# A change to a kernel

A Trainium2 kernel in Tile. Each change is traced through the code before it is run; then its result is given, and at the end why.

## The inputs

The reference program's inputs, by name, type and shape:

~~~text
x: float32 [8, 512, 2048]
ctx_4096: float32 [8, 512, 2048]
mask_Bx1x4096_ff1: float32 [8, 1, 2048]
g_xattn: float32 [1]
g_ffn: float32 [1]
L0_xattn_Wq: float32 [256, 512]
L0_xattn_bq: float32 [256]
L0_xattn_Wk: float32 [256, 512]
L0_xattn_bk: float32 [256]
L0_xattn_Wv: float32 [256, 512]
L0_xattn_bv: float32 [256]
L0_xattn_Wo: float32 [512, 256]
L0_xattn_bo: float32 [512]
L0_ffn_router_weight: float32 [64, 2048]
L0_ffn_router_bias: float32 [64]
L0_ffn_expert_bias: float32 [64, 2048]
~~~

## The kernel

This version passes the check below.

~~~python
import math
from contextlib import ExitStack
import concourse.bass as bass
import concourse.tile as tile
from concourse import mybir
from concourse.masks import make_identity
from concourse._compat import with_exitstack
F32 = mybir.dt.float32
BF16 = mybir.dt.bfloat16
AF = mybir.ActivationFunctionType
ALU = mybir.AluOpType
AX = mybir.AxisListType
PSUM = bass.MemoryType.PSUM
P = 128
EPS = 1e-5
NEG = -1e9
def bf16_terms(value, n):
    import ml_dtypes
    terms = []
    for _ in range(n):
        t = float(ml_dtypes.bfloat16(value))
        terms.append(t)
        value -= t
    assert value == 0.0
    return terms
@with_exitstack
def flamingo_gated_kernel(
    ctx: ExitStack,
    tc: tile.TileContext,
    x: bass.AP,
    c: bass.AP,
    masks: bass.AP,
    g_xattn: bass.AP,
    g_ffn: bass.AP,
    wqT: bass.AP,
    bq: bass.AP,
    wkT: bass.AP,
    bk: bass.AP,
    wvT: bass.AP,
    bv: bass.AP,
    woT: bass.AP,
    bo: bass.AP,
    rwT: bass.AP,
    rb: bass.AP,
    eb: bass.AP,
    out: bass.AP,
):
    nc = tc.nc
    B, D, S = x.shape
    DK = wqT.shape[1]
    E = eb.shape[0]
    H = 8
    DH = DK // H
    W = P
    NM = D // P
    NE = DK // P
    HR = P // DH
    CW = 512
    NCH = S // CW
    NPP = 2
    HW = NPP * W
    NH = CW // HW
    NK = S // P
    KC = CW // P
    NC = B * NCH
    NG = NC * NH
    SPB = NCH * NH
    SW = 512
    scale = 1.0 / math.sqrt(DH)
    const = ctx.enter_context(tc.tile_pool(name="const", bufs=1))
    work = ctx.enter_context(tc.tile_pool(name="work", bufs=2))
    small = ctx.enter_context(tc.tile_pool(name="small", bufs=2))
    ps_sc = ctx.enter_context(tc.tile_pool(name="ps_sc", bufs=1, space=PSUM))
    ps_tr = ctx.enter_context(tc.tile_pool(name="ps_tr", bufs=2, space=PSUM))
    ps_mm = ctx.enter_context(tc.tile_pool(name="ps_mm", bufs=2, space=PSUM))
    ctx.enter_context(tc.manual_schedule())
    def columns(ch):
        return slice((ch % NCH) * CW, (ch % NCH + 1) * CW)
    def rows_of(t, b, cs):
        return t[b, :, cs].rearrange("(m p) s -> p m s", p=P)
    raw, xn, cxs, mks, xr = {}, {}, {}, {}, {}
    def load_raw(b, i):
        m, j = i // (S // SW), i % (S // SW)
        t = work.tile([P, SW], F32, tag="raw", name=f"raw_{b}_{i}")
        nc.sync.dma_start(t, x[b, m * P : (m + 1) * P, j * SW : (j + 1) * SW])
        raw[b, i] = t
    def load_xn(ch):
        t = work.tile([P, NM, CW], F32, tag="xn", name=f"xn_{ch}")
        nc.sync.dma_start(t, rows_of(x, ch // NCH, columns(ch)))
        xn[ch] = t
    def load_cx(ch, h, queue=nc.sync, tag="cx"):
        t = work.tile([P, NM, HW], F32, tag=tag, name=f"cx_{ch}_{h}")
        s0 = (ch % NCH) * CW + h * HW
        queue.dma_start(t, rows_of(c, ch // NCH, slice(s0, s0 + HW)))
        cxs[ch, h] = t
    def load_mask(ch):
        t = work.tile([P, CW], F32, tag="mk", name=f"mk_{ch}", bufs=4)
        nc.sync.dma_start(t, masks[ch // NCH, :, columns(ch)].to_broadcast([P, CW]))
        mks[ch] = t
    def load_xr(ch, queue=nc.sync):
        t = work.tile([P, NM, CW], F32, tag="xr", name=f"xr_{ch}", bufs=6)
        queue.dma_start(t, rows_of(x, ch // NCH, columns(ch)))
        xr[ch] = t
    wv_sb = const.tile([P, NM, DK], F32, name="wv_sb")
    wq_sb = const.tile([P, NM, DK], F32, name="wq_sb")
    wk_sb = const.tile([P, NM, DK], F32, name="wk_sb")
    wo_sb = const.tile([P, NE, D], F32, name="wo_sb")
    rw_sb = const.tile([P, NK, E], F32, name="rw_sb")
    eb_sb = const.tile([2 * E, S], F32, name="eb_sb")
    bv_sb = const.tile([P, DK], F32, name="bv_sb")
    rb_sb = const.tile([P, E], F32, name="rb_sb")
    bq_sb = const.tile([P, NE], F32, name="bq_sb")
    bk_sb = const.tile([P, NE], F32, name="bk_sb")
    bo_sb = const.tile([P, NM], F32, name="bo_sb")
    gates = const.tile([P, 2], F32, name="gates")
    for j in range(NCH):
        xr[j] = work.tile([P, NM, CW], F32, tag="xr", name=f"xr_{j}", bufs=6)
    def load_first_x(m):
        for j in range(NCH):
            queue_ = nc.scalar if j >= NCH // 2 and m < NM - 1 else nc.sync
            queue_.dma_start(xr[j][:, m, :], x[0, m * P : (m + 1) * P, columns(j)])
    nc.sync.dma_start(wv_sb, wvT.rearrange("(m p) e -> p m e", p=P))
    load_cx(0, 0, nc.scalar)
    load_first_x(0)
    load_cx(0, 1)
    load_cx(1, 0, tag="o")
    nc.sync.dma_start(wq_sb, wqT.rearrange("(m p) e -> p m e", p=P))
    nc.scalar.dma_start(wk_sb, wkT.rearrange("(m p) e -> p m e", p=P))
    load_first_x(1)
    def load_rest():
        load_first_x(2)
        load_first_x(3)
        load_mask(0)
        nc.sync.dma_start(bv_sb, bv.partition_broadcast(P))
        with nc.allow_non_contiguous_dma(reason="short bias vectors onto partitions"):
            nc.sync.dma_start(bq_sb, bq.rearrange("(t p) -> p t", p=P))
            nc.sync.dma_start(bk_sb, bk.rearrange("(t p) -> p t", p=P))
            nc.sync.dma_start(bo_sb, bo.rearrange("(t p) -> p t", p=P))
        nc.sync.dma_start(gates[:, 0:1], g_xattn.partition_broadcast(P))
        nc.sync.dma_start(gates[:, 1:2], g_ffn.partition_broadcast(P))
        nc.sync.dma_start(rb_sb, rb.partition_broadcast(P))
        load_mask(1)
    def load_later_weights():
        nc.sync.dma_start(wo_sb, woT.rearrange("(t p) d -> p t d", p=P))
        nc.sync.dma_start(rw_sb, rwT.rearrange("(k p) e -> p k e", p=P))
        for i in range(2):
            nc.sync.dma_start(eb_sb[i * E : (i + 1) * E, :], eb)
    ident = const.tile([P, P], F32, name="ident")
    make_identity(nc, ident)
    ident2 = const.tile([P, E], F32, name="ident2")
    for i in range(2):
        nc.vector.tensor_copy(
            ident2[i * E : (i + 1) * E, :], ident[i * E : (i + 1) * E, i * E : (i + 1) * E]
        )
    ones = const.tile([P, P], F32, name="ones")
    nc.vector.memset(ones, 1.0 / S)
    negw = const.tile([P, P], BF16, name="negw")
    nc.vector.memset(negw, 0.0)
    terms = bf16_terms(NEG, 3)
    for r in range(HR):
        for i in reversed(range(3)):
            nc.vector.memset(negw[r * DH : r * DH + i + 1, :], terms[i])
    d1, d2 = slice(0, NM // 2), slice(NM // 2, NM)
    ws = [const.tile([P, NM // 2, DK], F32, name=f"ws{i}") for i in (1, 2, 4)]
    ws1, ws2, ws4 = ws
    w11, w12, w21, w22 = wk_sb[:, d1, :], wk_sb[:, d2, :], wq_sb[:, d1, :], wq_sb[:, d2, :]
    def weight_sums():
        nc.vector.tensor_tensor(ws1, w21, w22, ALU.add)
        nc.vector.tensor_tensor(ws2, ws1, w11, ALU.subtract)
        nc.vector.tensor_tensor(ws4, w12, ws2, ALU.subtract)
    def weight_sums_in_place():
        nc.vector.tensor_tensor(w21, w11, w21, ALU.subtract)
        nc.scalar.activation(w22, w22, AF.Copy, scale=-1.0)
    half = const.tile([P, NM], F32, name="half")
    nc.vector.memset(half, -0.5)
    tgates = const.tile([P, 2], F32, name="tgates")
    rwsum = const.tile([P, E], F32, name="rwsum")
    spare = const.tile([P, 1], F32, name="spare")
    def table_of_exps():
        nc.scalar.activation(spare, half[:, 0:1], AF.Exp)
    st1, ln1, st2, lns, nmrs = {}, {}, {}, {}, {}
    def aggregate(st, n, name, m0=0, m1=NM):
        if name not in lns:
            lns[name] = (
                small.tile([P, NM, 2], F32, tag="mv", name=f"mv{name}", bufs=4),
                small.tile([P, NM], F32, tag="var", name=f"v{name}"),
                small.tile([P, NM], F32, tag="rstd", name=f"rs{name}", bufs=4),
                small.tile([P, NM], F32, tag="newton", name=f"y{name}"),
                small.tile([P, NM], F32, tag="nmean", name=f"nmean{name}", bufs=4),
            )
        mv, v, r, y, nmean = lns[name]
        ms = slice(m0, m1)
        for m in range(m0, m1):
            nc.vector.bn_aggr(mv[:, m, :], st[:, m, :n, :])
        e = nc.gpsimd
        e.tensor_scalar(v[:, ms], mv[:, ms, 1], EPS, None, ALU.add)
        e.tensor_tensor(r[:, ms], v[:, ms], half[:, ms], ALU.pow)
        e.tensor_tensor(y[:, ms], r[:, ms], r[:, ms], ALU.mult)
        e.tensor_tensor(y[:, ms], y[:, ms], v[:, ms], ALU.mult)
        e.tensor_scalar(y[:, ms], y[:, ms], -0.5, 1.5, ALU.mult, ALU.add)
        e.tensor_tensor(r[:, ms], r[:, ms], y[:, ms], ALU.mult)
        e.tensor_scalar(nmean[:, ms], mv[:, ms, 0], -1.0, None, ALU.mult)
        if m1 == NM:
            del lns[name]
        return nmean, r
    def statistics(b, m, piece, x_):
        if b not in st1:
            st1[b] = small.tile([P, NM, S // 512, 6], F32, tag="st1", name=f"st1_{b}")
        nc.vector.bn_stats(st1[b][:, m, piece, :], x_)
    def stats_x(b, i):
        per = S // SW
        m, j = i // per, i % per
        t = raw.pop((b, i))
        for k in range(SW // 512):
            statistics(b, m, j * (SW // 512) + k, t[:, k * 512 : (k + 1) * 512])
    def shares_of_mean(b, ms=slice(0, NM)):
        if b not in nmrs:
            nmrs[b] = small.tile([P, NM], F32, tag="nmr", name=f"nmr_{b}")
        nmean, rs = ln1[b]
        nc.gpsimd.tensor_tensor(nmrs[b][:, ms], nmean[:, ms], rs[:, ms], ALU.mult)
    def norm(ch, ms=range(NM)):
        b = ch // NCH
        source = xr[ch] if ch < NCH else xn[ch]
        if ch not in xn:
            xn[ch] = work.tile([P, NM, CW], F32, tag="xn", name=f"xn_{ch}")
        for m in ms:
            nc.scalar.activation(
                xn[ch][:, m, :], source[:, m, :], AF.Identity,
                bias=nmrs[b][:, m : m + 1], scale=ln1[b][1][:, m : m + 1],
            )
    xts = {}
    c1, c2 = slice(0, CW // 2), slice(CW // 2, CW)
    def sums_of_x(ch, k):
        b11, b12 = xn[ch][:, d1, c1], xn[ch][:, d1, c2]
        b21, b22 = xn[ch][:, d2, c1], xn[ch][:, d2, c2]
        if k == 0:
            xts[ch] = work.tile([P, 3, NM // 2, CW // 2], F32, tag="xt", name=f"xt_{ch}", bufs=1)
        t2, t3, t4 = (xts[ch][:, i, :, :] for i in range(3))
        if k == 0:
            nc.gpsimd.tensor_tensor(t3, b22, b12, ALU.subtract)
        elif k == 1:
            nc.gpsimd.tensor_tensor(t2, t3, b11, ALU.add)
        else:
            nc.gpsimd.tensor_tensor(b12, b12, b11, ALU.subtract)
            nc.gpsimd.tensor_tensor(t4, t2, b21, ALU.subtract)
    qss, kss, vTs, m01s, mnegs = {}, {}, {}, {}, {}
    def mask(ch):
        m01 = work.tile([P, CW], F32, tag="m01", name=f"m01_{ch}", bufs=1)
        nc.vector.tensor_scalar(m01, mks[ch], 0.0, scale, ALU.is_gt, ALU.mult)
        mneg = work.tile([P, CW], BF16, tag="mneg", name=f"mneg_{ch}")
        nc.vector.tensor_scalar(mneg, m01, 0.0, None, ALU.is_equal)
        m01s[ch], mnegs[ch] = m01, mneg
    def new_queries_and_keys(ch):
        qss[ch] = work.tile([P, NE, CW], F32, tag="qs", name=f"qs_{ch}")
        kss[ch] = work.tile([P, NE, CW], F32, tag="ks", name=f"ks_{ch}")
    late = []
    def product(shape, name, r=None):
        if late:
            late.append(late.pop(0))
            r = late[0]
        if r is not None:
            return ps_sc.tile(shape, F32, tag=f"sc{r}", name=name)
        return ps_mm.tile(shape, F32, tag="mm", name=name)
    def first_queries_and_keys():
        parts = [(w, e, product([P, CW], f"pf_{i}_{e}", NE * i + e))
                 for i, w in enumerate((wq_sb, wk_sb)) for e in range(NE)]
        for m in range(NM):
            for i, (w, e, pt) in enumerate(parts):
                nc.tensor.matmul(
                    pt, w[:, m, e * P : (e + 1) * P], xn[0][:, m, :],
                    start=(m == 0), stop=(m == NM - 1),
                )
                if m < NM - 1:
                    continue
                if i < NE:
                    nc.scalar.activation(
                        qss[0][:, e, :], pt, AF.Identity, bias=bq_sb[:, e : e + 1]
                    )
                else:
                    nc.vector.scalar_tensor_tensor(
                        kss[0][:, e, :], pt, bk_sb[:, e : e + 1], m01s[0], ALU.add, ALU.mult
                    )
            yield
    def queries_and_keys(ch, e, between):
        es = slice(e * P, (e + 1) * P)
        x_, t_ = xn[ch], xts[ch]
        q, k = qss[ch][:, e, :], kss[ch][:, e, :]
        bq_, bk_ = bq_sb[:, e : e + 1], bk_sb[:, e : e + 1]
        s1, s5, u2, u4 = (
            work.tile([P, CW // 2], F32, tag=t, name=f"{t}_{ch}_{e}", bufs=1)
            for t in ("s1", "s5", "u2", "u4")
        )
        banks = [product([P, 2, CW // 2], f"qk_{ch}_{e}_0")]
        def block(i, w_, xb):
            out_ = banks[i // 2][:, i % 2, :]
            for j in range(NM // 2):
                nc.tensor.matmul(
                    out_, w_[:, j, es], xb[:, j, :], start=(j == 0), stop=(j == NM // 2 - 1)
                )
            return out_
        p1 = block(0, w11, x_[:, d1, c1])
        p6 = block(1, ws2, t_[:, 0, :, :])
        nc.vector.tensor_copy(s1, p1)
        nc.vector.tensor_tensor(u2, p6, s1, ALU.add)
        banks.append(product([P, 2, CW // 2], f"qk_{ch}_{e}_1"))
        p2 = block(2, w12, x_[:, d2, c1])
        p5 = block(3, ws1, x_[:, d1, c2])
        nc.vector.scalar_tensor_tensor(k[:, c1], p2, bk_, s1, ALU.add, ALU.add)
        nc.vector.tensor_copy(s5, p5)
        nc.gpsimd.tensor_tensor(u4, u2, s5, ALU.add)
        between(0)
        banks.append(product([P, 2, CW // 2], f"qk_{ch}_{e}_2"))
        p7 = block(4, w21, t_[:, 1, :, :])
        p3 = block(5, ws4, x_[:, d2, c2])
        u3 = work.tile([P, CW // 2], F32, tag="s1", name=f"u3_{ch}_{e}", bufs=1)
        nc.vector.scalar_tensor_tensor(u3, p7, bq_, u2, ALU.add, ALU.add)
        nc.gpsimd.tensor_tensor(q[:, c2], u3, s5, ALU.add)
        nc.vector.scalar_tensor_tensor(k[:, c2], p3, bk_, u4, ALU.add, ALU.add)
        between(1)
        banks.append(product([P, 2, CW // 2], f"qk_{ch}_{e}_3"))
        p4 = block(6, w22, t_[:, 2, :, :])
        nc.vector.tensor_tensor(q[:, c1], p4, u3, ALU.add)
        nc.vector.tensor_tensor(k, k, m01s[ch], ALU.mult)
    pvs = {}
    def values(ch, h, i, r=None):
        if (ch, h) not in pvs:
            pvs[ch, h] = product([P, NPP, DK], f"pv_{ch}_{h}", r)
        cx, pv = cxs[ch, h], pvs[ch, h]
        for m in range(NM):
            nc.tensor.matmul(
                pv[:, i, :], cx[:, m, i * W : (i + 1) * W], wv_sb[:, m, :],
                start=(m == 0), stop=(m == NM - 1),
            )
    def values_out(ch, h):
        pv = pvs.pop((ch, h))
        del cxs[ch, h]
        vT = work.tile([P, NPP, DK], F32, tag="vT", name=f"vT_{ch}_{h}", bufs=4)
        nc.vector.tensor_tensor(vT, pv, bv_sb[:, None, :].to_broadcast([P, NPP, DK]), ALU.add)
        vTs[ch, h] = vT
    pairs = {}
    def scores(g):
        ch, h = g // NH, g % NH
        sc = [ps_sc.tile([P, NPP, NE, W], F32, tag=f"sc{r}", name=f"sc_{g}_{r}") for r in range(HR)]
        rows = [slice(r * DH, (r + 1) * DH) for r in range(HR)]
        bias = mnegs[ch][:, h * HW : (h + 1) * HW].rearrange("p (a w) -> p a w", w=W)
        for r in range(HR):
            nc.tensor.matmul(
                sc[r], negw[rows[r], :],
                bias[rows[r], :, None, :].to_broadcast([DH, NPP, NE, W]),
                start=True, stop=False,
            )
        for i in range(NPP):
            ws = slice(h * HW + i * W, h * HW + (i + 1) * W)
            for e in range(NE):
                for r in range(HR):
                    nc.tensor.matmul(
                        sc[r][:, i, e, :], qss[ch][rows[r], e, ws], kss[ch][rows[r], e, ws],
                        start=False, stop=(i == NPP - 1 and e == NE - 1),
                    )
        nmx = small.tile([P, HR, NPP, NE], F32, tag="nmx", name=f"nmx_{g}")
        at = [work.tile([P, H, W], F32, tag="at", name=f"at_{g}_{i}", bufs=4) for i in range(NPP)]
        rsum = small.tile([P, NPP, H], F32, tag="rsum", name=f"rsum_{g}")
        pairs[g] = {"sc": sc, "nmx": nmx, "at": at, "rsum": rsum, "atT": {}}
    def maxima(g, rs):
        p = pairs[g]
        for r in rs:
            nc.vector.tensor_reduce(p["nmx"][:, r, :, :], p["sc"][r], AX.X, ALU.max, negate=True)
    def exps(g, q):
        p = pairs[g]
        i = q // 2
        for r in (2 * (q % 2), 2 * (q % 2) + 1):
            for e in range(NE):
                h = e * HR + r
                nc.scalar.activation(
                    p["at"][i][:, h, :], p["sc"][r][:, i, e, :], AF.Exp,
                    bias=p["nmx"][:, r, i, e : e + 1], accum_out=p["rsum"][:, i, h : h + 1],
                )
    def divide(g, i, engine=None):
        p = pairs[g]
        rs = p["rsum"][:, i, :]
        nc.vector.reciprocal(rs, rs)
        (engine or nc.gpsimd).tensor_tensor(
            p["at"][i], p["at"][i], rs[:, :, None].to_broadcast([P, H, W]), ALU.mult
        )
    os_ = {}
    def turn(g, k):
        p = pairs[g]
        i, e = k // NE, k % NE
        if e == 0:
            p["atT"][i] = work.tile([P, H, W], F32, tag="atT", name=f"atT_{g}_{i}")
        pt = ps_tr.tile([P, HR, W], F32, tag="tr", name=f"pt_{g}_{k}")
        for r in range(HR):
            nc.tensor.transpose(pt[:, r, :], p["at"][i][:, e * HR + r, :], ident)
        p["pt"] = pt
    def turned(g, k):
        p = pairs[g]
        i, e = k // NE, k % NE
        nc.scalar.copy(p["atT"][i][:, e * HR : (e + 1) * HR, :], p.pop("pt"))
    def weigh(g):
        p = pairs[g]
        ch, hf = g // NH, g % NH
        if late:
            pa = product([P, NE, NPP, W], f"pa_{g}")
        else:
            pa = ps_tr.tile([P, NE, NPP, W], F32, tag="tr", name=f"pa_{g}")
        for i in range(NPP):
            for h in range(H):
                e, r = h // HR, h % HR
                nc.tensor.matmul(
                    pa[r * DH : (r + 1) * DH, e, i, :], vTs[ch, hf][:, i, h * DH : (h + 1) * DH],
                    p["atT"][i][:, h, :], start=True, stop=True,
                )
        p["pa"] = pa
    def weighed(g):
        ch, hf = g // NH, g % NH
        if hf == 0:
            os_[ch] = work.tile([P, NE, CW], F32, tag="o", name=f"o_{ch}")
        nc.scalar.copy(
            os_[ch][:, :, hf * HW : (hf + 1) * HW],
            pairs[g]["pa"].rearrange("p e i w -> p e (i w)"),
        )
        del pairs[g], vTs[ch, hf]
    x1T, lgT, pos, pls = {}, {}, {}, {}
    whole = slice(0, CW)
    halves = [slice(i * HW, (i + 1) * HW) for i in range(NH)]
    def gelu(ch, cs=whole):
        o = os_[ch][:, :, cs]
        nc.scalar.activation(o, o, AF.Gelu)
    def attend(ch, m, cs=whole, r=None, engine=None, tag=("x1T", 4)):
        po = product([P, CW], f"po_{ch}_{m}_{cs.start}", r)
        for e in range(NE):
            nc.tensor.matmul(
                po[:, cs], wo_sb[:, e, m * P : (m + 1) * P], os_[ch][:, e, cs],
                start=(e == 0), stop=(e == NE - 1),
            )
        xc = xr[ch][:, m, cs]
        t = work.tile([P, CW], F32, tag=tag[0], name=f"t_{ch}_{m}_{cs.start}", bufs=tag[1])
        nc.vector.scalar_tensor_tensor(
            t[:, cs], po[:, cs], bo_sb[:, m : m + 1], mks[ch][:, cs], ALU.add, ALU.mult
        )
        (engine or nc.gpsimd).tensor_tensor(xc, t[:, cs], xc, ALU.add)
    st2n = {}
    def statistics2(ch, m, cs=whole):
        b = ch // NCH
        if b not in st2:
            st2[b] = small.tile([P, NM, NCH + 1, 6], F32, tag="st2", name=f"st2_{b}")
        n = st2n.get((b, m), 0)
        st2n[b, m] = n + 1
        nc.vector.bn_stats(st2[b][:, m, n, :], xr[ch][:, m, cs])
    def turn_x(ch, k, engine=None):
        px = ps_tr.tile([P, NM, P], F32, tag="tr", name=f"px_{ch}_{k}")
        for m in range(NM):
            nc.tensor.transpose(px[:, m, :], xr[ch][:, m, k * P : (k + 1) * P], ident)
        t = work.tile([P, NM, P], F32, tag="x1T", name=f"x1T_{ch}_{k}", bufs=4)
        if engine is nc.vector:
            nc.vector.tensor_copy(t, px)
        else:
            nc.scalar.copy(t, px)
        x1T[ch, k] = t
    def logits(ch, ms=slice(0, NM)):
        pl = product([P, D], f"pl_{ch}_{ms.start}")
        for k in range(KC):
            rows = slice((k % 2) * E, (k % 2 + 1) * E)
            nc.tensor.matmul(
                pl[rows, ms.start * P : ms.stop * P], rw_sb[:, (ch % NCH) * KC + k, :],
                x1T[ch, k][:, ms, :].rearrange("p m d -> p (m d)"),
                start=(k < 2), stop=(k >= KC - 2),
            )
        if ms.stop == NM:
            for k in range(KC):
                del x1T[ch, k]
        pls[ch] = pl
    def logits_out(ch, ms=slice(0, NM)):
        b = ch // NCH
        ds = slice(ms.start * P, ms.stop * P)
        pl = pls.pop(ch)[:, ds]
        if ch % NCH == 0:
            lgT[b] = work.tile([P, D], F32, tag="lgT", name=f"lgT_{b}", bufs=1)
            nc.vector.tensor_copy(lgT[b], pl)
        else:
            nc.vector.tensor_tensor(lgT[b][:, ds], pl, lgT[b][:, ds], ALU.add)
    experts = {}
    def gather(b, ms=range(NM)):
        t = experts[b]
        if 0 in ms:
            t["pg"] = ps_tr.tile([P, NM, E], F32, tag="tr", name=f"pg_{b}")
            t["lg"] = small.tile([P, NM, E], F32, tag="lg", name=f"lg_{b}", bufs=1)
        for m in ms:
            nc.tensor.matmul(
                t["pg"][:, m, :], lgT[b][:, m * P : (m + 1) * P], ident2, start=True, stop=True
            )
    def gathered(b):
        t = experts[b]
        nc.scalar.copy(t["lg"], t["pg"])
        t["pg"] = t["lg"]
    def choose(b):
        t = experts[b]
        lg, rs = t["lg"], t["rs"]
        for m in range(NM):
            nc.vector.scalar_tensor_tensor(
                lg[:, m, :], t["pg"][:, m, :], rs[:, m : m + 1], rb_sb, ALU.mult, ALU.add
            )
        nm = small.tile([P, NM], F32, tag="nm", name=f"nm_{b}")
        nc.vector.tensor_reduce(nm, lg, AX.X, ALU.max, negate=True)
        es = small.tile([P, NM], F32, tag="es", name=f"es_{b}")
        t.update(es=es, nm=nm)
    def choose_exps(b):
        t = experts[b]
        lg, es, nm = t["lg"], t["es"], t["nm"]
        for m in range(NM):
            nc.scalar.activation(
                lg[:, m, :], lg[:, m, :], AF.Exp, bias=nm[:, m : m + 1],
                accum_out=es[:, m : m + 1],
            )
    def select(b):
        t = experts[b]
        lg, es = t["lg"], t["es"]
        nc.vector.reciprocal(es, es)
        nc.vector.tensor_tensor(lg, lg, es[:, :, None].to_broadcast([P, NM, E]), ALU.mult)
        top = small.tile([P, NM, 8], F32, tag="top", name=f"top_{b}")
        rest = small.tile([P, NM, E], F32, tag="rest", name=f"rest_{b}", bufs=1)
        for m in range(NM):
            nc.vector.max(top[:, m, :], lg[:, m, :])
        a = small.tile([P, NM], F32, tag="xa", name=f"xa_{b}")
        d = small.tile([P, NM], F32, tag="xd", name=f"xd_{b}")
        nc.vector.tensor_reduce(a, top, AX.X, ALU.add)
        for m in range(NM):
            nc.vector.match_replace(rest[:, m, :], top[:, m, :], lg[:, m, :], 0.0)
        nc.vector.tensor_tensor(rest, lg, rest, ALU.subtract)
        nc.gpsimd.tensor_tensor(a, a, t["rs"], ALU.mult)
        nc.gpsimd.tensor_scalar_mul(a, a, tgates[:, 1:2])
        nc.gpsimd.tensor_tensor(d, a, t["nmean"], ALU.mult)
        nc.gpsimd.tensor_scalar(a, a, 1.0, None, ALU.add)
        t.update(a=a, d=d, rest=rest)
    def turn_weights(b):
        t = experts[b]
        rest = t.pop("rest")
        wT = small.tile([P, NM // 2, P], F32, tag="wT", name=f"wT_{b}", bufs=1)
        pw = product([P, NM // 2, P], f"pw_{b}", None if late else 1)
        for mp in range(NM // 2):
            nc.tensor.transpose(
                pw[:, mp, :], rest[:, 2 * mp : 2 * mp + 2, :].rearrange("p m e -> p (m e)"), ident
            )
        nc.scalar.activation(wT, pw, AF.Copy, scale=tgates[:, 1:2])
        t["wT"] = wT
    def scale_x(b, k, rows=range(2), engine=None):
        t = experts[b]
        j, mp = k // 2, k % 2
        for i in rows:
            m = 2 * mp + i
            xc = xr[b * NCH + j][:, m, :]
            a, d = t["a"][:, m : m + 1], t["d"][:, m : m + 1]
            if engine is nc.scalar:
                nc.scalar.activation(xc, xc, AF.Identity, bias=d, scale=a)
            else:
                nc.gpsimd.tensor_scalar(xc, xc, a, d, ALU.mult, ALU.add)
    held = {}
    def mix(b, k, hold=False):
        t = experts[b]
        j, mp = k // 2, k % 2
        js = slice(j * CW, (j + 1) * CW)
        held[b, k] = []
        for i in range(2):
            rows = slice(i * E, (i + 1) * E)
            pt = product([P, CW], f"pb_{b}_{k}_{i}")
            nc.tensor.matmul(pt, t["wT"][rows, mp, :], eb_sb[rows, js], start=True, stop=True)
            held[b, k].append(pt)
        if not hold:
            added(b, k)
    def added(b, k, queues=(nc.sync,)):
        j, mp = k // 2, k % 2
        ch = b * NCH + j
        n = 2 // len(queues)
        for i, pt in enumerate(held.pop((b, k))):
            xc = xr[ch][:, 2 * mp + i, :]
            nc.vector.tensor_tensor(xc, pt, xc, ALU.add)
            if (i + 1) % n == 0:
                ms = slice(2 * mp + i + 1 - n, 2 * mp + i + 1)
                queues[i // n].dma_start(rows_of(out, b, columns(ch))[:, ms, :], xr[ch][:, ms, :])
        if mp == 1:
            del xr[ch]
    def mix_with_x(b, k):
        t = experts[b]
        j, mp = k // 2, k % 2
        pb = [product([P, CW], f"pb_{b}_{k}_{i}") for i in range(2)]
        for i in range(2):
            nc.tensor.matmul(
                pb[i], ident, xr[b * NCH + j][:, 2 * mp + i, :], start=True, stop=False
            )
        for i in range(2):
            rows = slice(i * E, (i + 1) * E)
            nc.tensor.matmul(
                pb[i], t["wT"][rows, mp, :], eb_sb[rows, j * CW : (j + 1) * CW],
                start=False, stop=True,
            )
        held[b, k] = pb
    def mixed_with_x(b, k, i):
        j, m = k // 2, 2 * (k % 2) + i
        ch = b * NCH + j
        nc.scalar.copy(xr[ch][:, m, :], held[b, k][i])
        nc.sync.dma_start(rows_of(out, b, columns(ch))[:, m, :], xr[ch][:, m, :])
    projections = first_queries_and_keys()
    for i in range(NPP):
        values(0, 0, i)
    new_queries_and_keys(0)
    load_rest()
    nc.scalar.activation(spare, half[:, 0:1], AF.Identity)
    for i in range(NPP):
        values(0, 1, i)
    pvs[1, 0] = ps_tr.tile([P, NPP, DK], F32, tag="tr", name="pv_1_0")
    for i in range(NPP):
        values(1, 0, i)
    for m in range(NM):
        for j in range(NCH):
            statistics(0, m, j, xr[j][:, m, :])
        ln1[0] = aggregate(st1[0], S // 512, "1_0", m, m + 1)
        shares_of_mean(0, slice(m, m + 1))
        norm(0, (m,))
        norm(1, (m,))
        if m == NM - 1:
            mask(0)
            weight_sums()
            values_out(0, 0)
            values_out(0, 1)
            values_out(1, 0)
        next(projections)
    st1.pop(0)
    for k in range(3):
        sums_of_x(1, k)
    weight_sums_in_place()
    load_cx(1, 1)
    load_later_weights()
    nc.scalar.activation(tgates, gates, AF.Tanh)
    nc.vector.tensor_scalar_mul(bo_sb, bo_sb, tgates[:, 0:1])
    NPIECE = NM * S // SW
    queue = [(b, i) for b in range(1, B) for i in range(NPIECE)]
    for i in range(2):
        load_raw(*queue.pop(0))
    def router_sums():
        nc.vector.tensor_reduce(rwsum, rw_sb.rearrange("p k e -> p e k"), AX.X, ALU.add)
    def centre_router():
        pr = ps_tr.tile([P, E], F32, tag="tr", name="pr")
        nc.tensor.matmul(pr, ones, rwsum, start=True, stop=True)
        nc.vector.tensor_tensor(
            rw_sb, rw_sb, pr[:, None, :].to_broadcast([P, NK, E]), ALU.subtract
        )
    LAG = 12
    PER = NPIECE // SPB
    last = NC - 1
    pieces_left = [(b, i) for b in range(1, B) for i in range(NPIECE)]
    for g in range(NG - NH):
        ch, h = g // NH, g % NH
        even = h == 0
        nxt = ch + 1
        g1 = g - 1 if g >= 1 else None
        g2 = g - 2 if g >= 2 else None
        n_pieces = [2, 2, 4, 4, 4][g] if g < 5 else PER
        pieces = [pieces_left.pop(0) for _ in range(n_pieces) if pieces_left]
        mb, mk = (g - LAG) // SPB, (g - LAG) % SPB
        steps = [mk] if mb >= 0 else []
        xch = ch - 2 if even and ch >= 2 else None
        lch = ch - 2 if not even and ch >= 2 else None
        pch = ch - 1 if not even and ch >= 1 else None
        vals = [] if (nxt, h) in ((1, 0), (last, NH - 1)) else [(nxt, h)]
        b4 = ch // NCH - 1
        fin = g % SPB if b4 >= 0 else None
        def turn_(k):
            if g1 is not None:
                turn(g1, k)
                turned(g1, k)
        def turn_x_(k):
            if xch is not None:
                turn_x(xch, k)
        if even:
            if nxt > 1:
                load_cx(nxt, 1)
            if nxt < last and nxt + 1 >= NCH:
                load_xn(nxt + 1)
        elif nxt < last:
            load_cx(nxt + 1, 0)
        if even and NCH <= ch - 1:
            load_xr(ch - 1)
        scores(g)
        if g2 is not None:
            weigh(g2)
            weighed(g2)
        maxima(g, (0, 1))
        maxima(g, (2, 3))
        def read_x(n):
            for b, i in pieces[:n]:
                stats_x(b, i)
                if queue:
                    load_raw(*queue.pop(0))
            del pieces[:n]
        exps(g, 0)
        if even:
            if xch is not None:
                for m in (2, 3):
                    attend(xch, m)
                del os_[xch], mks[xch]
            exps(g, 1)
            exps(g, 2)
            if g > 0:
                mask(nxt)
            turn_(0)
            turn_(1)
            exps(g, 3)
            if fin != 4:
                for k in steps:
                    scale_x(mb, k)
            if g > 0:
                divide(g, 0)
            if g == 0:
                load_mask(2)
        else:
            exps(g, 1)
            if lch is not None:
                logits(lch)
                logits_out(lch)
            turn_(0)
            exps(g, 2)
            exps(g, 3)
            for k in steps:
                scale_x(mb, k)
            if g > 1:
                divide(g, 0)
            b1 = g // SPB + 1
            if g % SPB == 5 and b1 < B:
                ln1[b1] = aggregate(st1.pop(b1), S // 512, f"1_{b1}")
                shares_of_mean(b1)
        def between(i):
            if even:
                if g == 0 and i == 0:
                    divide(g, 0)
                    mask(nxt)
                turn_x_(i)
            elif i == 0:
                if g == 1:
                    divide(g, 0)
                turn_(1)
                if fin == 3:
                    gather(b4)
                    gathered(b4)
                if pch is not None:
                    gelu(pch)
            else:
                turn_(2)
                if pch is not None and nxt < last:
                    load_mask(nxt + 1)
        if even:
            new_queries_and_keys(nxt)
        queries_and_keys(nxt, h, between)
        if fin == 3:
            choose(b4)
        divide(g, 1)
        if not even and nxt < last:
            if (nxt + 1) % NCH == 0:
                norm(nxt + 1)
            sums_of_x(nxt + 1, 0)
        if fin == 4:
            select(b4)
        def stats():
            sch = xch if fin != 4 else None
            if fin == 5:
                sch = ch - 2
            if sch is not None:
                for m in range(NM):
                    statistics2(sch, m)
            read_x(PER)
        if fin != 4:
            stats()
        if fin == 2:
            nmean, rs = aggregate(st2.pop(b4), NCH, f"2_{b4}")
            experts[b4] = {"nmean": nmean, "rs": rs}
        if even:
            turn_x_(2)
            for c_, h_ in vals:
                values(c_, h_, 0, 0)
                turn_(2)
                values(c_, h_, 1)
            if not vals:
                turn_(2)
            if nxt < last and (nxt + 1) % NCH:
                norm(nxt + 1, (0, 1))
            for c_, h_ in vals:
                values_out(c_, h_)
            if fin == 4:
                stats()
            if fin == 4:
                turn_weights(b4)
            turn_x_(3)
            turn_(3)
            if nxt < last and (nxt + 1) % NCH:
                norm(nxt + 1, (2, 3))
            if fin == 4:
                for k in steps:
                    scale_x(mb, k)
        else:
            turn_(3)
            if pch is not None:
                table_of_exps()
            if fin == 3:
                choose_exps(b4)
            for c_, h_ in vals:
                values(c_, h_, 0, 0)
                values(c_, h_, 1)
                values_out(c_, h_)
            if pch is not None:
                for m in (0, 1):
                    attend(pch, m, r=m + 1)
            if nxt < last:
                sums_of_x(nxt + 1, 1)
                sums_of_x(nxt + 1, 2)
        if g == 1:
            nc.scalar.activation(wo_sb, wo_sb, AF.Copy, scale=tgates[:, 0:1])
        if g == 2:
            router_sums()
        if g == 3:
            centre_router()
        read_x(len(pieces))
        for k in steps:
            mix(mb, k)
    z, b, h0 = last, B - 1, NG - NH
    g = h0 + 1
    t_raw = ("raw", 2)
    def turn_(g_, *ks):
        for k in ks:
            turn(g_, k)
            turned(g_, k)
    load_xr(z - 1)
    for k in (2, 3):
        scale_x(b - 1, k)
    scores(h0)
    weigh(h0 - 2)
    weighed(h0 - 2)
    maxima(h0, (0, 1))
    maxima(h0, (2, 3))
    exps(h0, 0)
    exps(h0, 1)
    for m in (2, 3):
        attend(z - 2, m, tag=t_raw)
    divide(h0, 0)
    turn_(h0 - 1, 0, 1)
    exps(h0, 2)
    mix(b - 1, 2)
    turn_(h0 - 1, 2)
    exps(h0, 3)
    turn_(h0 - 1, 3)
    turn_x(z - 2, 0, nc.vector)
    turn_x(z - 2, 1, nc.vector)
    divide(h0, 1)
    values(z, 1, 0)
    scores(g)
    weigh(h0 - 1)
    weighed(h0 - 1)
    maxima(g, (0, 1))
    maxima(g, (2, 3))
    turn_(h0, 0)
    exps(g, 0)
    values(z, 1, 1)
    values_out(z, 1)
    turn_(h0, 1)
    exps(g, 1)
    divide(g, 0)
    turn_x(z - 2, 2, nc.vector)
    exps(g, 2)
    mix(b - 1, 3)
    load_xr(z)
    exps(g, 3)
    divide(g, 1)
    turn_(h0, 2)
    turn_x(z - 2, 3, nc.vector)
    turn_(h0, 3)
    gelu(z - 1)
    weigh(h0)
    weighed(h0)
    for k in (4, 5):
        scale_x(b - 1, k)
    logits(z - 2)
    logits_out(z - 2)
    for m in range(NM):
        statistics2(z - 2, m)
    turn_(g, 0, 1)
    late += [0, 1, 2, 3, None, None]
    for m in (0, 1):
        attend(z - 1, m, tag=t_raw)
    turn_(g, 2, 3)
    weigh(g)
    weighed(g)
    gelu(z)
    for m in (2, 3):
        attend(z - 1, m, tag=t_raw)
    for k in (6, 7):
        scale_x(b - 1, k)
    mix(b - 1, 4)
    table_of_exps()
    xz = work.tile([P, KC, NM, P], F32, tag="xn", name="xz")
    for k in range(KC):
        x1T[z, k] = xz[:, k, :, :]
    def turn_last(m):
        px = ps_tr.tile([P, KC, P], F32, tag="tr", name=f"px_{z}_m{m}")
        for k in range(KC):
            nc.tensor.transpose(px[:, k, :], xr[z][:, m, k * P : (k + 1) * P], ident)
        nc.scalar.copy(xz[:, :, m, :], px)
    for m in (0, 1):
        attend(z, m, engine=nc.vector, tag=t_raw)
        statistics2(z - 1, m)
        statistics2(z, m)
        turn_x(z - 1, m)
    mix(b - 1, 5)
    attend(z, 2, engine=nc.vector, tag=t_raw)
    turn_x(z - 1, 2)
    attend(z, 3, engine=nc.vector, tag=t_raw)
    for m in (2, 3):
        statistics2(z - 1, m)
        statistics2(z, m)
    experts[b] = dict(zip(("nmean", "rs"), aggregate(st2.pop(b), NCH, f"2_{b}")))
    turn_x(z - 1, 3)
    turn_last(0)
    turn_last(1)
    logits(z - 1)
    logits_out(z - 1)
    turn_last(2)
    turn_last(3)
    most = slice(0, NM - 1)
    logits(z, most)
    logits_out(z, most)
    logits(z, slice(NM - 1, NM))
    logits_out(z, slice(NM - 1, NM))
    gather(b, range(NM - 1))
    gather(b, (NM - 1,))
    for k in (6, 7):
        mix_with_x(b - 1, k)
    choose(b)
    choose_exps(b)
    mixed_with_x(b - 1, 6, 0)
    mixed_with_x(b - 1, 6, 1)
    mixed_with_x(b - 1, 7, 0)
    select(b)
    turn_weights(b)
    mixed_with_x(b - 1, 7, 1)
    for k in range(2 * NCH):
        scale_x(b, k, (0,), nc.scalar)
        scale_x(b, k, (1,))
    for k in range(2 * NCH):
        mix(b, k, hold=True)
        added(b, k, {0: (nc.sync,) * 2, 2 * NCH - 1: (nc.sync, nc.scalar)}.get(k, (nc.sync,)))
_TRANSPOSED = ["L0_xattn_Wq", "L0_xattn_Wk", "L0_xattn_Wv", "L0_xattn_Wo", "L0_ffn_router_weight"]
_INS = [
    "x", "ctx_4096", "mask_Bx1x4096_ff1", "g_xattn", "g_ffn",
    "L0_xattn_Wq", "L0_xattn_bq", "L0_xattn_Wk", "L0_xattn_bk", "L0_xattn_Wv", "L0_xattn_bv",
    "L0_xattn_Wo", "L0_xattn_bo",
    "L0_ffn_router_weight", "L0_ffn_router_bias", "L0_ffn_expert_bias",
]
_OUT = ((8, 512, 2048), "float32")
def kernel(**inputs):
    import numpy as np
    import concourse.bacc as bacc
    from concourse.bass_utils import run_bass_kernel_spmd
    nc = bacc.Bacc("TRN2", target_bir_lowering=False, num_devices=1)
    arrays, args = {}, []
    for name in _INS:
        a = np.asarray(inputs[name])
        a = np.ascontiguousarray(a.T if name in _TRANSPOSED else a)
        arrays[f"in_{name}"] = a
        args.append(
            nc.dram_tensor(f"in_{name}", a.shape, mybir.dt.from_np(a.dtype), kind="ExternalInput").ap()
        )
    shape, dtype = _OUT
    res = nc.dram_tensor(
        "out_dram", shape, mybir.dt.from_np(np.dtype(dtype)), kind="ExternalOutput"
    ).ap()
    with tile.TileContext(nc) as tc:
        flamingo_gated_kernel(tc, *args, res)
    r = run_bass_kernel_spmd(nc, [arrays], core_ids=[0])
    return r.results[0]["out_dram"]
~~~

## The check

Each version is built for the chip and then run in the instruction-level simulator with its race detector on. The run must end, and the outputs must be finite and agree with the reference within bounds. A version can fail by a data race, a semaphore race, a deadlock, NaN or inf, wrong values, a read of memory that it has not written, or a refusal by the build. The simulator fills memory that was never written with NaN and refuses most reads of bytes that still belong to an earlier tile. Tile gives a tile its slot at its first write; tiles of one tag take their slots in the order in which the code first writes them, while other ready work may be reordered; a deadlock over slots is found when the kernel is built.

## Change 1, to the kernel above

~~~diff
--- before.py
+++ after.py
@@ -480,10 +480,12 @@
         else:
             nc.vector.tensor_tensor(lgT[b][:, ds], pl, lgT[b][:, ds], ALU.add)
     experts = {}
+    def span(ms):
+        return slice(ms[0], ms[-1] + 1)
     def gather(b, ms=range(NM)):
         t = experts[b]
+        t["pg"] = ps_tr.tile([P, NM, E], F32, tag="tr", name=f"pg_{b}_{ms[0]}")
         if 0 in ms:
-            t["pg"] = ps_tr.tile([P, NM, E], F32, tag="tr", name=f"pg_{b}")
             t["lg"] = small.tile([P, NM, E], F32, tag="lg", name=f"lg_{b}", bufs=1)
         for m in ms:
             nc.tensor.matmul(
@@ -493,56 +495,60 @@
         t = experts[b]
         nc.scalar.copy(t["lg"], t["pg"])
         t["pg"] = t["lg"]
-    def choose(b):
+    def choose(b, ms=range(NM)):
         t = experts[b]
-        lg, rs = t["lg"], t["rs"]
-        for m in range(NM):
+        if 0 in ms:
+            t["nm"] = small.tile([P, NM], F32, tag="nm", name=f"nm_{b}")
+            t["es"] = small.tile([P, NM], F32, tag="es", name=f"es_{b}")
+        lg, rs, s = t["lg"], t["rs"], span(ms)
+        for m in ms:
             nc.vector.scalar_tensor_tensor(
                 lg[:, m, :], t["pg"][:, m, :], rs[:, m : m + 1], rb_sb, ALU.mult, ALU.add
             )
-        nm = small.tile([P, NM], F32, tag="nm", name=f"nm_{b}")
-        nc.vector.tensor_reduce(nm, lg, AX.X, ALU.max, negate=True)
-        es = small.tile([P, NM], F32, tag="es", name=f"es_{b}")
-        t.update(es=es, nm=nm)
-    def choose_exps(b):
+        nc.vector.tensor_reduce(t["nm"][:, s], lg[:, s, :], AX.X, ALU.max, negate=True)
+    def choose_exps(b, ms=range(NM)):
         t = experts[b]
         lg, es, nm = t["lg"], t["es"], t["nm"]
-        for m in range(NM):
+        for m in ms:
             nc.scalar.activation(
                 lg[:, m, :], lg[:, m, :], AF.Exp, bias=nm[:, m : m + 1],
                 accum_out=es[:, m : m + 1],
             )
-    def select(b):
+    def select(b, ms=range(NM)):
         t = experts[b]
-        lg, es = t["lg"], t["es"]
-        nc.vector.reciprocal(es, es)
-        nc.vector.tensor_tensor(lg, lg, es[:, :, None].to_broadcast([P, NM, E]), ALU.mult)
-        top = small.tile([P, NM, 8], F32, tag="top", name=f"top_{b}")
-        rest = small.tile([P, NM, E], F32, tag="rest", name=f"rest_{b}", bufs=1)
-        for m in range(NM):
+        if 0 in ms:
+            t["top"] = small.tile([P, NM, 8], F32, tag="top", name=f"top_{b}")
+            t["rest"] = small.tile([P, NM, E], F32, tag="rest", name=f"rest_{b}", bufs=1)
+            t["a"] = small.tile([P, NM], F32, tag="xa", name=f"xa_{b}")
+            t["d"] = small.tile([P, NM], F32, tag="xd", name=f"xd_{b}")
+        s = span(ms)
+        lg, es, top, rest, a, d = (t[n] for n in ("lg", "es", "top", "rest", "a", "d"))
+        nc.vector.reciprocal(es[:, s], es[:, s])
+        nc.vector.tensor_tensor(
+            lg[:, s, :], lg[:, s, :], es[:, s, None].to_broadcast([P, len(ms), E]), ALU.mult
+        )
+        for m in ms:
             nc.vector.max(top[:, m, :], lg[:, m, :])
-        a = small.tile([P, NM], F32, tag="xa", name=f"xa_{b}")
-        d = small.tile([P, NM], F32, tag="xd", name=f"xd_{b}")
-        nc.vector.tensor_reduce(a, top, AX.X, ALU.add)
-        for m in range(NM):
+        nc.vector.tensor_reduce(a[:, s], top[:, s, :], AX.X, ALU.add)
+        for m in ms:
             nc.vector.match_replace(rest[:, m, :], top[:, m, :], lg[:, m, :], 0.0)
-        nc.vector.tensor_tensor(rest, lg, rest, ALU.subtract)
-        nc.gpsimd.tensor_tensor(a, a, t["rs"], ALU.mult)
-        nc.gpsimd.tensor_scalar_mul(a, a, tgates[:, 1:2])
-        nc.gpsimd.tensor_tensor(d, a, t["nmean"], ALU.mult)
-        nc.gpsimd.tensor_scalar(a, a, 1.0, None, ALU.add)
-        t.update(a=a, d=d, rest=rest)
-    def turn_weights(b):
+        nc.vector.tensor_tensor(rest[:, s, :], lg[:, s, :], rest[:, s, :], ALU.subtract)
+        nc.gpsimd.tensor_tensor(a[:, s], a[:, s], t["rs"][:, s], ALU.mult)
+        nc.gpsimd.tensor_scalar_mul(a[:, s], a[:, s], tgates[:, 1:2])
+        nc.gpsimd.tensor_tensor(d[:, s], a[:, s], t["nmean"][:, s], ALU.mult)
+        nc.gpsimd.tensor_scalar(a[:, s], a[:, s], 1.0, None, ALU.add)
+    def turn_weights(b, mps=range(NM // 2)):
         t = experts[b]
-        rest = t.pop("rest")
-        wT = small.tile([P, NM // 2, P], F32, tag="wT", name=f"wT_{b}", bufs=1)
-        pw = product([P, NM // 2, P], f"pw_{b}", None if late else 1)
-        for mp in range(NM // 2):
+        rest, s = t["rest"], span(mps)
+        if 0 in mps:
+            pool, tag = (work, "s1") if late else (small, "wT")
+            t["wT"] = pool.tile([P, NM // 2, P], F32, tag=tag, name=f"wT_{b}", bufs=1)
+        pw = product([P, NM // 2, P], f"pw_{b}_{mps[0]}", None if late else 1)
+        for mp in mps:
             nc.tensor.transpose(
                 pw[:, mp, :], rest[:, 2 * mp : 2 * mp + 2, :].rearrange("p m e -> p (m e)"), ident
             )
-        nc.scalar.activation(wT, pw, AF.Copy, scale=tgates[:, 1:2])
-        t["wT"] = wT
+        nc.scalar.activation(t["wT"][:, s, :], pw[:, s, :], AF.Copy, scale=tgates[:, 1:2])
     def scale_x(b, k, rows=range(2), engine=None):
         t = experts[b]
         j, mp = k // 2, k % 2
@@ -554,24 +560,18 @@
                 nc.scalar.activation(xc, xc, AF.Identity, bias=d, scale=a)
             else:
                 nc.gpsimd.tensor_scalar(xc, xc, a, d, ALU.mult, ALU.add)
-    held = {}
-    def mix(b, k, hold=False):
+    def mix(b, k, queues=(nc.sync,)):
         t = experts[b]
         j, mp = k // 2, k % 2
-        js = slice(j * CW, (j + 1) * CW)
-        held[b, k] = []
+        ch, js = b * NCH + j, slice(j * CW, (j + 1) * CW)
+        pts = []
         for i in range(2):
             rows = slice(i * E, (i + 1) * E)
             pt = product([P, CW], f"pb_{b}_{k}_{i}")
             nc.tensor.matmul(pt, t["wT"][rows, mp, :], eb_sb[rows, js], start=True, stop=True)
-            held[b, k].append(pt)
-        if not hold:
-            added(b, k)
-    def added(b, k, queues=(nc.sync,)):
-        j, mp = k // 2, k % 2
-        ch = b * NCH + j
+            pts.append(pt)
         n = 2 // len(queues)
-        for i, pt in enumerate(held.pop((b, k))):
+        for i, pt in enumerate(pts):
             xc = xr[ch][:, 2 * mp + i, :]
             nc.vector.tensor_tensor(xc, pt, xc, ALU.add)
             if (i + 1) % n == 0:
@@ -579,26 +579,6 @@
                 queues[i // n].dma_start(rows_of(out, b, columns(ch))[:, ms, :], xr[ch][:, ms, :])
         if mp == 1:
             del xr[ch]
-    def mix_with_x(b, k):
-        t = experts[b]
-        j, mp = k // 2, k % 2
-        pb = [product([P, CW], f"pb_{b}_{k}_{i}") for i in range(2)]
-        for i in range(2):
-            nc.tensor.matmul(
-                pb[i], ident, xr[b * NCH + j][:, 2 * mp + i, :], start=True, stop=False
-            )
-        for i in range(2):
-            rows = slice(i * E, (i + 1) * E)
-            nc.tensor.matmul(
-                pb[i], t["wT"][rows, mp, :], eb_sb[rows, j * CW : (j + 1) * CW],
-                start=False, stop=True,
-            )
-        held[b, k] = pb
-    def mixed_with_x(b, k, i):
-        j, m = k // 2, 2 * (k % 2) + i
-        ch = b * NCH + j
-        nc.scalar.copy(xr[ch][:, m, :], held[b, k][i])
-        nc.sync.dma_start(rows_of(out, b, columns(ch))[:, m, :], xr[ch][:, m, :])
     projections = first_queries_and_keys()
     for i in range(NPP):
         values(0, 0, i)
@@ -846,10 +826,10 @@
     turn_(h0 - 1, 2)
     exps(h0, 3)
     turn_(h0 - 1, 3)
+    divide(h0, 1)
+    values(z, 1, 0)
     turn_x(z - 2, 0, nc.vector)
     turn_x(z - 2, 1, nc.vector)
-    divide(h0, 1)
-    values(z, 1, 0)
     scores(g)
     weigh(h0 - 1)
     weighed(h0 - 1)
@@ -861,23 +841,22 @@
     values_out(z, 1)
     turn_(h0, 1)
     exps(g, 1)
-    divide(g, 0)
     turn_x(z - 2, 2, nc.vector)
-    exps(g, 2)
     mix(b - 1, 3)
     load_xr(z)
-    exps(g, 3)
-    divide(g, 1)
+    divide(g, 0)
     turn_(h0, 2)
+    exps(g, 2)
     turn_x(z - 2, 3, nc.vector)
     turn_(h0, 3)
-    gelu(z - 1)
-    weigh(h0)
-    weighed(h0)
-    for k in (4, 5):
-        scale_x(b - 1, k)
+    exps(g, 3)
+    scale_x(b - 1, 4)
     logits(z - 2)
     logits_out(z - 2)
+    divide(g, 1)
+    weigh(h0)
+    gelu(z - 1)
+    weighed(h0)
     for m in range(NM):
         statistics2(z - 2, m)
     turn_(g, 0, 1)
@@ -885,15 +864,16 @@
     for m in (0, 1):
         attend(z - 1, m, tag=t_raw)
     turn_(g, 2, 3)
+    attend(z - 1, 2, tag=t_raw)
     weigh(g)
     weighed(g)
     gelu(z)
-    for m in (2, 3):
-        attend(z - 1, m, tag=t_raw)
-    for k in (6, 7):
-        scale_x(b - 1, k)
+    table_of_exps()
+    attend(z - 1, 3, tag=t_raw)
     mix(b - 1, 4)
-    table_of_exps()
+    scale_x(b - 1, 5)
+    for m in (0, 1):
+        statistics2(z - 1, m)
     xz = work.tile([P, KC, NM, P], F32, tag="xn", name="xz")
     for k in range(KC):
         x1T[z, k] = xz[:, k, :, :]
@@ -902,49 +882,61 @@
         for k in range(KC):
             nc.tensor.transpose(px[:, k, :], xr[z][:, m, k * P : (k + 1) * P], ident)
         nc.scalar.copy(xz[:, :, m, :], px)
-    for m in (0, 1):
-        attend(z, m, engine=nc.vector, tag=t_raw)
-        statistics2(z - 1, m)
-        statistics2(z, m)
-        turn_x(z - 1, m)
-    mix(b - 1, 5)
-    attend(z, 2, engine=nc.vector, tag=t_raw)
-    turn_x(z - 1, 2)
-    attend(z, 3, engine=nc.vector, tag=t_raw)
-    for m in (2, 3):
-        statistics2(z - 1, m)
-        statistics2(z, m)
-    experts[b] = dict(zip(("nmean", "rs"), aggregate(st2.pop(b), NCH, f"2_{b}")))
-    turn_x(z - 1, 3)
+    def rows_known(ms):
+        nmean, rs = aggregate(st2[b], NCH, f"2_{b}", ms[0], ms[-1] + 1)
+        experts.setdefault(b, {}).update(nmean=nmean, rs=rs)
+    up, low = range(NM // 2), range(NM // 2, NM)
+    attend(z, 0, engine=nc.vector, tag=t_raw)
+    statistics2(z, 0)
+    turn_x(z - 1, 0)
+    attend(z, 1, engine=nc.vector, tag=t_raw)
+    statistics2(z, 1)
+    for k in range(1, KC):
+        turn_x(z - 1, k)
+    rows_known(up)
+    scale_x(b - 1, 6)
     turn_last(0)
     turn_last(1)
     logits(z - 1)
     logits_out(z - 1)
+    mix(b - 1, 5)
+    logits(z, slice(0, NM // 2))
+    logits_out(z, slice(0, NM // 2))
+    attend(z, 2, engine=nc.vector, tag=t_raw)
+    gather(b, up)
+    attend(z, 3, engine=nc.vector, tag=t_raw)
+    choose(b, up)
+    choose_exps(b, up)
     turn_last(2)
+    mix(b - 1, 6)
+    for m in low:
+        statistics2(z - 1, m)
+        statistics2(z, m)
+    rows_known(low)
+    select(b, up)
     turn_last(3)
-    most = slice(0, NM - 1)
-    logits(z, most)
-    logits_out(z, most)
-    logits(z, slice(NM - 1, NM))
-    logits_out(z, slice(NM - 1, NM))
-    gather(b, range(NM - 1))
-    gather(b, (NM - 1,))
-    for k in (6, 7):
-        mix_with_x(b - 1, k)
-    choose(b)
-    choose_exps(b)
-    mixed_with_x(b - 1, 6, 0)
-    mixed_with_x(b - 1, 6, 1)
-    mixed_with_x(b - 1, 7, 0)
-    select(b)
-    turn_weights(b)
-    mixed_with_x(b - 1, 7, 1)
-    for k in range(2 * NCH):
-        scale_x(b, k, (0,), nc.scalar)
-        scale_x(b, k, (1,))
-    for k in range(2 * NCH):
-        mix(b, k, hold=True)
-        added(b, k, {0: (nc.sync,) * 2, 2 * NCH - 1: (nc.sync, nc.scalar)}.get(k, (nc.sync,)))
+    scale_x(b - 1, 7)
+    logits(z, slice(NM // 2, NM))
+    logits_out(z, slice(NM // 2, NM))
+    turn_weights(b, (0,))
+    gather(b, low)
+    choose(b, low)
+    choose_exps(b, low)
+    for j in range(NCH):
+        scale_x(b, 2 * j, (0,), nc.scalar)
+        scale_x(b, 2 * j, (1,))
+    mix(b, 0)
+    mix(b, 2)
+    select(b, low)
+    mix(b, 4)
+    mix(b, 6)
+    mix(b - 1, 7)
+    turn_weights(b, (1,))
+    for j in range(NCH):
+        scale_x(b, 2 * j + 1, (0,), nc.scalar)
+        scale_x(b, 2 * j + 1, (1,))
+    for j in range(NCH):
+        mix(b, 2 * j + 1, (nc.sync,) if j < NCH - 1 else (nc.sync, nc.scalar))
 _TRANSPOSED = ["L0_xattn_Wq", "L0_xattn_Wk", "L0_xattn_Wv", "L0_xattn_Wo", "L0_ffn_router_weight"]
 _INS = [
     "x", "ctx_4096", "mask_Bx1x4096_ff1", "g_xattn", "g_ffn",
~~~

### Trace

1. The diff in order.
 - `span`, `gather`: a new `tr` PSUM tile per call; `lg` only when 0 is in `ms`.
 - `choose`, `choose_exps`, `select`: take a row range; `nm`, `es`, `top`, `rest`, `a`, `d` are made once and kept in `t`.
 - `turn_weights`: by `mps`; `wT` moves to `work` tag `s1` in the tail.
 - `mix` absorbs `added`; `mix_with_x` and `mixed_with_x` go.
 - Tail: `divide`, `values`, `exps`, `gelu`, `weigh`, `scale_x`, `attend` are reordered; statistics and router run for `up` = range(0,2), then `low` = range(2,4).

2. Constants: NM=4, NCH=4, NH=2, SPB=8, NG=64, h0=62, g=63, z=31, b=7, E=64. A `pg` tile is 4·64·4 = 1024 bytes, within one 2 KiB bank.

3. Do the main-loop callers still work? `gather(b4)` has `ms[0]`=0 and makes `pg` and `lg`; `gathered` copies all four rows; `choose(b4)` makes `nm` and `es`; `select(b4)` spans slice(0,4). `turn_weights(b4)` has an empty `late`, so it takes `small` tag `wT` and `sc1` as before. `rest` is no longer popped, but a tile's release hangs on its accessors, and `lg` (also bufs=1) was always left in the dictionary. These callers behave as before.

4. Does the reordered h0/g section read anything early? `divide(g, 0)` follows `exps(g, 0)` and `exps(g, 1)`, which fill `at[0]` and `rsum[:,0]`. `divide(g, 1)` follows `exps(g, 2)` and `exps(g, 3)`, and `turn_(g, 0, 1)` comes later. `at` has four slots: h0 and g take two each, and h0-1 is turned before `exps(g, 0)`. `values(z, 1, 0)` holds one `mm` tile until `values_out`; in between only `sc` and `tr` tiles are made. Closed.

5. Can `weigh(h0)` held across `gelu(z - 1)` block? Its `pa` takes a `tr` slot; `gelu` needs only `os_[30]`, completed by `weighed(62-1)`; then `weighed(h0)` drains it. `o_31` needs the slot of `o_29`, whose last readers `attend(z - 2, 2..3)` are earlier. `logits(z - 2)` comes after `turn_x(z - 2, 3)`, so all four `x1T` exist.

6. Statistics: `aggregate` reads `st[:, m, :4, :]`. Are four entries written per row? Chunk 28 writes n=0 for every row at g=61 (fin=5, sch=28). Chunk 29 writes n=1 in the tail loop over NM. For rows 0 and 1, chunk 30 writes n=2 after both its attends and chunk 31 writes n=3 after `attend(z, 0)` and `attend(z, 1)`. Then `rows_known(up)`. Rows 2 and 3 get n=2 and n=3 in the `low` loop, after `attend(z, 3)`, before `rows_known(low)`. No row is counted twice.

7. Does the second `aggregate` make fresh tiles and lose rows 0 and 1? The name "2_7" enters `lns` on the first call; `m1`=2 does not satisfy `if m1 == NM`, so it stays. The second call reuses the five tiles and deletes the entry at m1=4. Thus `rs` and `nmean` are one tile each, with both halves written. Every GpSimd operand there is SBUF.

8. Logits for chunk 31. `turn_last(0)` and `turn_last(1)` write `xz[:, :, 0:2, :]`; `logits(z, slice(0, 2))` reads only those and writes `pl[rows, 0:256]`. Only `ms.stop == NM` deletes `x1T`, so the second call at 2..4 still finds it, after `turn_last(2)` and `turn_last(3)`. `start=(k < 2)` is once per 64-row half; the Trainium skill on PSUM says first_mm clears the bank's bits in the quadrants written, so rows 64..127 do not disturb rows 0..63. `logits_out` adds just `ds` into `lgT`, after chunk 30's addition. `gather(b, up)` reads `lgT` columns 0..255, complete by then.

9. Router halves. `gather(b, up)` writes `pg[:, 0:2]`, and `choose(b, up)` reads those. `gather(b, low)` makes `pg_7_2` and replaces `t["pg"]` after that read was issued; `choose(b, low)` reads rows 2 and 3 only. `choose_exps` writes `es` for its own rows before `select` inverts `es[:, s]`. `es[:, s, None]` is [128,2,1], broadcast to [128,2,64]. `rest[:, s]` is filled by `match_replace` before the subtraction reads it. `a` is written by `tensor_reduce`, `d` from `a`. Nothing unwritten is touched.

10. Weights. `turn_weights(b, (0,))` transposes `rest` rows 0..1 and copies `pw[:, 0:1]` to `wT[:, 0:1]`; `(1,)` does rows 2..3 after `select(b, low)`. `pw[:, s]` covers exactly what was transposed. Is `s1` the right slot? `s1` is [128,256] F32, 1024 bytes, like [128,2,128]; its last user `u3` belongs to chunk 31's projections, long read. Batch 6's `wT` stays in `small`, so `mix(b - 1, 7)` issued after the new `wT` still reads the old weights; sharing the single slot there would have been a cycle.

11. PSUM slots once `late` is set. Rotation gives sc1, sc2, sc3, mm, mm, sc0, and so on. Each `attend`, `logits` and `turn_weights` is drained by the very next consumer; `mix` holds two tiles from consecutive rotation entries, which are distinct slots or both `mm` buffers. `weigh(g)` is followed by `weighed(g)`. In `tr`, `pg_7_0` stays while `attend(z, 3)` runs, which uses no `tr` slot, and `choose(b, up)` releases it before `turn_last(2)`. No wait reaches back to a later instruction.

12. Output coverage and `xr`. Batch 6: scale/mix k=4, 5, 6, 7 each once, scale first; `mix` deletes `xr[ch]` at odd k, after its even partner. Batch 7: even k=0,2,4,6 are scaled and mixed, then odd. `scale_x` overwrites `xr` rows 0..1 after their statistics and transposes, rows 2..3 after `turn_last(3)`. `load_xr(z)` still follows `mix(b - 1, 3)`, keeping six live chunks. For k=7 two queues give n=1, one row each. `a_6` remains for `scale_x(b - 1, 7)` since `xa` has two slots.

13. Forecast: no fault is met. The riskiest new access is the split `wT` in tag `s1` beside the still-live batch-6 `wT`; `pool, tag = (work, "s1") if late else (small, "wT")` closes it, and the retained `lns` entry closes the split statistics. A pass is expected.

Verdict before the run: it passes the check (chance of passing: 88 in 100).

### Result

The version passed the check. It also gave the right result on a Trainium2 chip.

## Why change 1 passed

A near version deadlocked:

~~~text
DeadlockException: Deadlock detected!
Tile wT_7_13453 (needed by I-13456, InstActivation from kernel.py::550) is waiting for a slot of tag 'wT' of pool 'small' (bufs=1); all of that tag's slots are held by wT_6_12714.
If the tiles on a line above must be live at the same time, raise bufs= for their tag or give some of them another tag.
  line 964, in kernel: with tile.TileContext(nc) as tc:
~~~

From that version to this one:

~~~diff
--- before.py
+++ after.py
@@ -542,5 +542,6 @@
         rest, s = t["rest"], span(mps)
         if 0 in mps:
-            t["wT"] = small.tile([P, NM // 2, P], F32, tag="wT", name=f"wT_{b}", bufs=1)
+            pool, tag = (work, "s1") if late else (small, "wT")
+            t["wT"] = pool.tile([P, NM // 2, P], F32, tag=tag, name=f"wT_{b}", bufs=1)
         pw = product([P, NM // 2, P], f"pw_{b}_{mps[0]}", None if late else 1)
         for mp in mps:
~~~

The riskiest place is the moved `mix(b - 1, 7)`. In the tail, `turn_weights(b, (0,))` first writes batch 7's `wT`, then `mix(b, 0)`, `mix(b, 2)`, `mix(b, 4)` and `mix(b, 6)` read it, and only then does `mix(b - 1, 7)` read batch 6's weights. Two `wT` tiles are live at once, yet tag `wT` in `small` has bufs=1.

`pool, tag = (work, "s1") if late else (small, "wT")` keeps them apart. `late` is filled in the tail, so `wT_7` goes to `s1`, where a [P, 256] F32 tile has the same 1024 bytes as [P, 2, 128] and whose last user, `u3` of chunk 31, was read long before.

The near version lacks that line. Its message says `wT_7_13453`, needed by the activation I-13456, waits for tag `wT`, held by `wT_6_12714`. The holder's last readers are the matmuls of `mix(b - 1, 7)`, queued on TensorE behind batch 7 matmuls that need `wT_7`. The rule, from the message and the Tile slot rule, is that tiles live together need separate slots. The kernel before the change had one slot safely: both `mix_with_x` calls stood before `turn_weights(b)`.

The trace in hindsight. The forecast was right. Step 10 decided it: it saw that batch 6's `wT` is still read after the new one is written, and that sharing the single slot would be a cycle, which the near version's message confirms. The recounted numbers hold: 1024 bytes for `s1` and for `wT`, six live `xr` chunks at `load_xr(z)`, four `st2` entries per row, rotation sc1, sc2, sc3, mm, mm, sc0. The pass settles the doubts over the split `aggregate`, the `pg` tiles and the PSUM rotation for this input. No step rested on left-out lines.

To carry over. When a change moves a reader of an old tile behind the first write of the next tile of the same tag, count the tiles live together against `bufs`, and check whether the moved reader is queued behind users of the new tile.
